# Selective state-space block, rotary attention and two routed expert layers

A Trainium2 kernel in raw Bass, and a series of changes to it. Each change is traced through the code, then its result is given.

The kernel gives each engine its own instruction queue and orders the queues with named semaphores that count completed instructions. The state-space part runs 32 steps, 16 states for each half of 2048 tokens: ACT writes exponentials into PSUM banks 0 to 3, Pool forms the products `ssm_dBu`, and DVE runs the scan and weighs its result with C. PE spreads rows of `bc_parts` into banks 4 and 5 for that weighing and accumulates y in banks 6 and 7, while ACT saves the last column of each first-half scan in `ssm_carry`. In attention, DVE reduces score tiles held in a ring of three PSUM banks to row maxima, and PE may refill a bank only after `s1_read` has counted its reader. Layer norms, routing and expert matmuls surround these parts and follow the same scheme of counted increments and waits.

## The inputs

The reference program's inputs, by name, type and shape:

~~~text
L0_attn_x: float32 [1, 2048, 128]
L0_attn_ln_g: float32 [128]
L0_attn_ln_b: float32 [128]
L0_attn_w1_w: float32 [128, 128]
L0_attn_w1_b: float32 [128]
L0_attn_v1_w: float32 [128, 128]
L0_attn_v1_b: float32 [128]
L0_attn_w2_w: float32 [128, 128]
L0_attn_w2_b: float32 [128]
L0_attn_conv_w: float32 [128, 1, 3]
L0_attn_A_log: float32 [128, 16]
L0_attn_D_skip: float32 [128]
L0_attn_W_dt: float32 [128, 128]
L0_attn_b_dt: float32 [128]
L0_attn_W_B: float32 [128, 16]
L0_attn_W_C: float32 [128, 16]
L0_ffn_Wr: float32 [128, 8]
L0_ffn_br: float32 [8]
L0_ffn_W1: float32 [8, 128, 512]
L0_ffn_b1: float32 [8, 512]
L0_ffn_W2: float32 [8, 512, 128]
L0_ffn_b2: float32 [8, 128]
L0_c: float32 [1, 128]
L0_wmod: float32 [128, 768]
L1_attn_Wq: float32 [128, 128]
L1_attn_bq: float32 [128]
L1_attn_Wk: float32 [128, 128]
L1_attn_bk: float32 [128]
L1_attn_Wv: float32 [128, 128]
L1_attn_bv: float32 [128]
L1_attn_Wo: float32 [128, 128]
L1_attn_bo: float32 [128]
L1_ffn_router_w: float32 [8, 128]
L1_ffn_w1: float32 [8, 128, 512]
L1_ffn_w2: float32 [8, 512, 128]
L1_c: float32 [1, 128]
L1_wmod: float32 [128, 768]
~~~

## The kernel

This version passes the check below. Parts that the changes do not touch are left out, as marked.

~~~python
from contextlib import ExitStack
import numpy as np
import concourse.bass as bass
from concourse import mybir
F32 = mybir.dt.float32
BF16 = mybir.dt.bfloat16
ALU = mybir.AluOpType
ACT = mybir.ActivationFunctionType
AX = mybir.AxisListType
D = 128
L = 2048
C = 512
NC = L // C
TILES = L // 128
TPC = C // 128
HALF = L // 2
NS = 16
B_RING = 4
DA_BANK, C_BANK, Y_BANK = 0, 4, 6
EPS = 1e-5
COLS = ["ln_g", "ln_b", "w1_b", "v1_b", "w2_b", "b_dt", "D_skip", "conv0", "conv1", "conv2",
        "c0", "c1", "bq", "bk", "bo", "part1", "part2"]
COL = {n: i for i, n in enumerate(COLS)}
A_LOG = len(COLS)
NCOLS = A_LOG + NS
MATS = ["mean", "ident", "w1", "v1", "w2", "W_dt", "W_BC", "WqT", "WkT", "WvT", "WoT", "group", "rotate", "bv_rows"]
FIRST_MATS = 4
MAT = {n: i for i, n in enumerate(MATS)}
SA, CA, GA, SB, CB, GB = range(6)
NE = 8
HC = 4
CAP = 308
REP = 128 // NE
EARLY = 2
ROUND_MMS = 5
ROUNDS = 8
I32 = mybir.dt.int32
NH = 16
HD = D // NH
UN = 4
KT = TILES
SCALE = float(HD) ** -0.5
THETA = 10000.0
TWO_MINUS_ONES = float(np.array([0xBF80BF80], np.uint32).view(np.float32)[0])
SHIFT = 2
VM = 32
SPAN = L // HD
STORES = NC + 1
PAIRED = 3 * HD
MAIN = 2 * PAIRED + 2 * HD
EXT = 64
STACK_LOADS = 14
def maxima_order():
    order = []
    for hf in range(2):
        for j in range(TPC):
            for c in range(NC):
                order += [(8 * hf + TPC * side + j, c, side) for side in range(2)]
    return order
MAXIMA = maxima_order()
SN = len(MAXIMA)
RING = 3
LEAD = 4
ROW0_AFTER = 10
ENTRIES = 2 * KT + 2
def entry(kt, hf, rows=True):
    return 2 * kt + hf + (rows and kt > ROW0_AFTER)
ROW0 = 2 * ROW0_AFTER + 2
ROW1 = ENTRIES - 1
def build(nc, xT_in, cols_in, mats_in, wmod_in, bcsel_in, router_in, digits_in, cos_in, sin_in, spread_in, moe_in, out):
    with ExitStack() as ctx:
        def sb(name, shape, dt=F32):
            return ctx.enter_context(nc.sbuf_tensor(name, shape, dt))
        def phase():
            inner = ExitStack()
            return inner, lambda name, shape, dt=F32: inner.enter_context(nc.sbuf_tensor(name, shape, dt))
        def sem(name):
            return ctx.enter_context(nc.semaphore(name))
        psum = ctx.enter_context(nc.psum_tensor("psum", [128, 8, C], F32))
        def banks(b, n):
            return psum[:, b:b + n, :].rearrange("p b c -> p (b c)")
        cols = sb("cols", [128, NCOLS])
# ... lines 83 to 101 left out
        def col(name):
            return cols[:, COL[name]:COL[name] + 1]
        def mat(name):
            return mats[:, MAT[name], :]
        def modc(layer, j):
            return mod[:, 6 * layer + j:6 * layer + j + 1]
# ... lines 108 to 124 left out
        gates_dram = [nc.dram_tensor(f"gates_dram{n}", (NE, L), F32).ap() for n in range(2)]
# ... lines 126 to 134 left out
        ssm_scope, ssm_sb = phase()
        x1pad = ssm_sb("x1pad", [128, L + 2])
        conv_a = ssm_sb("conv_a", [128, 2, C])
        conv_b = ssm_sb("conv_b", [128, 2, C])
        vT = ssm_sb("vT", [128, L])
        uT = ssm_sb("uT", [128, L])
        dt_x = ssm_sb("dt_x", [128, L])
        dt_z = ssm_sb("dt_z", [128, L])
        dt_w = ssm_sb("dt_w", [128, L])
        dt_ln = ssm_sb("dt_ln", [128, L])
        conv_y, bc_r1, dt_abs, dt_e, dt_r = h0T, normT, dt_z, dt_z, dt_ln
        dtT = ssm_sb("dtT", [128, L])
        dtuT = ssm_sb("dtuT", [128, L])
        bc_p1 = ssm_sb("bc_p1", [128, L], BF16)
        bc_p2 = ssm_sb("bc_p2", [128, L], BF16)
        bc_parts = ssm_sb("bc_parts", [128, L], BF16)
        expA = ssm_sb("expA", [128, NS])
        negA = ssm_sb("negA", [128, NS])
        ssm_b = ssm_sb("ssm_b", [128, B_RING, HALF])
        ssm_dBu = h0T[:].rearrange("p (k t) -> p k t", k=2)
        ssm_h = ssm_sb("ssm_h", [128, 2, HALF])
        ssm_g = ssm_sb("ssm_g", [128, 2, HALF])
        ssm_carry = ssm_sb("ssm_carry", [128, NS])
        yvT = dt_x
        ssm_scope.close()
        moe_scope, moe_sb = phase()
        gate_eq = moe_sb("gate_eq", [128, L])
        gate_rank = moe_sb("gate_rank", [128, L])
        gate_valid = moe_sb("gate_valid", [128, L])
        gate_bc = moe_sb("gate_bc", [128, 2, L])
        hidden = moe_sb("hidden", [128, 2, HC, C])
        gated = moe_sb("gated", [128, 2, C])
        moe_acc = moe_sb("moe_acc", [128, L])
# ... lines 168 to 187 left out
        b_dram = nc.dram_tensor("b_dram", (NS, L), F32).ap()
        attnT = h0T
        q_dram = nc.dram_tensor("q_dram", (128, 3, 2, 2, C), BF16).ap()
        k_dram = nc.dram_tensor("k_dram", (128, 3, L), BF16).ap()
        o_dram = nc.dram_tensor("o_dram", (128, NC, C), F32).ap()
        sums_dram = nc.dram_tensor("sums_dram", (NH, NC, C), F32).ap()
# ... lines 194 to 271 left out
        ms = []
        for layer in range(2):
            m = {n: sem(f"l{layer}_{n}") for n in names}
            m["weights_in"] = [sem(f"l{layer}_weights_in{k}") for k in range(2)]
            m["gates_in"] = [sem(f"l{layer}_gates_in{k}") for k in range(2)]
            ms.append(m)
        block = ctx.enter_context(nc.Block())
        def ln_steps(first, count, *parts):
            for s in range(NC * first, NC * (first + count) + 3):
                for part, behind in parts:
                    if NC * first <= s - behind < NC * (first + count):
                        part(s - behind)
        def chunk(t, c):
            return t[:, c * C:(c + 1) * C]
        def half(t, hf):
            return t[:, hf * HALF:(hf + 1) * HALF]
        def side_rows(side):
            return slice(EXT * side, EXT * (side + 1))
        def load_q(eng, h, u):
            rows, stack = bass.ds(h * HD, HD), q_stack[:, u]
            for side in range(2):
                lo = EXT * side
                every = q_dram[rows, :, side].rearrange("i b f t -> (i b) (f t)")
                eng.dma_start(stack[lo:lo + 2 * PAIRED, 0, :], every.unsqueeze(0).to_broadcast([2, PAIRED, HALF])).then_inc(stack_in[u], 16)
                eng.dma_start(stack[lo + 2 * PAIRED:lo + MAIN, 0, :], q_dram[rows, 0:2, side].rearrange("i b f t -> i b (f t)")).then_inc(stack_in[u], 16)
                eng.dma_start(stack[lo + SHIFT:lo + SHIFT + HD, 1, :], q_dram[rows, 2, side].rearrange("i f t -> i (f t)")).then_inc(stack_in[u], 16)
        def load_k(eng, h, u):
            rows, stack, ext = bass.ds(h * HD, HD), k_stack[:, u, :], k_ext[u // 2][:, u % 2, :]
            for side in range(2):
                lo = EXT * side
                for a in range(3):
                    times = 3 if a < 2 else 2
                    at = lo + a * PAIRED
                    eng.dma_start(stack[at:at + times * HD], k_dram[rows, a, :].unsqueeze(1).to_broadcast([HD, times, L])).then_inc(stack_in[u], 16)
                eng.dma_start(ext[lo + SHIFT:lo + SHIFT + HD], k_dram[rows, 2, :]).then_inc(stack_in[u], 16)
        @block.sync
        def _(sp):
# ... lines 309 to 316 left out
            def ssm_inputs():
                sp.wait_ge(bc_r1_ready, 2)
                sp.dma_start(b_dram, bc_r1[0:NS, :]).then_inc(b_stored, 16)
                sp.wait_ge(b_stored, 16)
# ... lines 321 to 325 left out
            def moe(layer):
                m = ms[layer]
                w1_in, w2_in = moe_in[layer][:2]
                def weights(e, k):
                    at = bass.ds(e, 1)
                    sp.dma_start(w1s[:, k, :], w1_in[at].rearrange("o p f -> (o p) f")).then_inc(m["weights_in"][k], 16)
                    sp.dma_start(w2s[:, k, :, :], w2_in[at].rearrange("o p c d -> (o p) c d")).then_inc(m["weights_in"][k], 16)
                    if layer == 0:
                        b1_in, b2_in = moe_in[layer][2:]
                        sp.dma_start(b1s[:, k, :], b1_in[at].rearrange("o p c -> (o p) c")).then_inc(m["weights_in"][k], 16)
                        sp.dma_start(b2s[:, k, :], b2_in[at].rearrange("o p c -> (o p) c")).then_inc(m["weights_in"][k], 16)
                def gates(e, k):
                    sp.dma_start(gate_bc[:, k, :], gates_dram[layer][bass.ds(e, 1)].rearrange("o t -> (o t)").partition_broadcast(128)).then_inc(m["gates_in"][k], 16)
# ... lines 339 to 342 left out
                if layer == 0:
                    sp.wait_ge(early_copied, NC)
                    weights(EARLY, 0)
                sp.wait_ge(m["rep_ready"] if layer else m["gates_final"], 1)
                final = gates_rep if layer else gate_valid
                sp.dma_start(gates_dram[layer], final[0:128:REP, :]).then_inc(m["gates_stored"], 16)
# ... lines 349 to 377 left out
                def store(u, sums_at, o_at):
                    sp.dma_start(sums_at, o_sb[HD:128:32, u % 2, :]).then_inc(o_stored[u % 2], 16)
                    for j in range(NC):
                        sp.dma_start(o_at(j), o_sb[32 * j:32 * j + HD, u % 2, :]).then_inc(o_stored[u % 2], 16)
# ... lines 382 to 412 left out
        def _(pe):
            mm = nc.tensor.matmul
            def modulation():
                pe.wait_ge(wmod_loaded, 16)
                pe.wait_ge(silu_c_ready, 1)
                for j in range(12):
                    i = mm(psum[:, 7, j:j + 1], wmod[:, j, :], silu_c[:, j // 6:j // 6 + 1],
                           start=True, stop=True)
                i.then_inc(mod_ps_ready, 1)
# ... lines 422 to 442 left out
                def spread_rstd(n):
                    c = n % NC
                    pe.wait_ge(ln_rstd_ready, n + 1)
                    for t in range(TPC):
                        i = mm(psum[:, 4 + c, t * 128:(t + 1) * 128],
                               ln_rstd[:, c % 2, t:t + 1].to_broadcast([128, 128]), mat("ident"), start=True, stop=True)
                    i.then_inc(ln_bc_ready, 1)
                ln_steps(first, len(sources), (var, 2), (spread_rstd, 3), (mean, 0))
            def ssm_inputs():
# ... lines 452 to 456 left out
                for c in range(NC):
                    pe.wait_ge(x1_ready, c + 1)
                    pe.wait_ge(v_ready, c + 1)
                    pe.wait_ge(u_ready, c + 1)
                    mm(psum[:, c, :], mat("W_dt"), chunk(uT, c), start=True, stop=True).then_inc(dt_ps, 1)
                    mm(psum[:, 4 + c, :], mat("W_BC"), chunk(uT, c), start=True, stop=True).then_inc(bc_ps, 1)
            def ssm_scan():
                def skip(hf):
                    if hf:
                        pe.wait_ge(yv_ready, hf)
                    for j in range(2):
                        mm(psum[:, Y_BANK + j, :], diag_skip[:], chunk(uT, 2 * hf + j),
                           start=True, stop=False, skip_group_check=True)
                def spread_c(n):
                    hf, k = n // NS, n % NS
                    if n:
                        pe.wait_ge(g_ready, n)
                    for j in range(2):
                        at = hf * HALF + j * C
                        i = mm(psum[:, C_BANK + j, :], bcsel[:, NS + k:NS + k + 1].to_broadcast([128, 128]),
                               bc_parts[:, at:at + C], start=True, stop=True)
                    i.then_inc(c_bc_ready, 1)
                def add_y(n):
                    pe.wait_ge(g_ready, n + 1)
                    for j in range(2):
                        i = mm(psum[:, Y_BANK + j, :], mat("ident"), ssm_g[:, n % 2, j * C:(j + 1) * C],
                               start=False, stop=n % NS == NS - 1, skip_group_check=True)
                    i.then_inc(y_added, 1)
                pe.wait_ge(bc_parts_ready, 2)
                pe.wait_ge(bcsel_ready, 1)
                pe.wait_ge(diag_ready, 1)
                spread_c(0)
                skip(0)
                for n in range(2 * NS):
                    if n + 1 < 2 * NS:
                        spread_c(n + 1)
                    add_y(n)
                    if n == NS - 1:
                        skip(1)
            def ssm_out():
                for c in range(NC):
                    pe.wait_ge(yv_ready, c // 2 + 1)
                    if c == 0:
                        pe.wait_ge(g_ready, 2 * NS)
                    mm(psum[:, c, :], mat("w2"), chunk(yvT, c), start=True, stop=True).then_inc(w2_ps, 1)
            def route(layer, done):
# ... lines 503 to 510 left out
            def spread_gates(layer):
                m = ms[layer]
                pe.wait_ge(m["wide_ready"], 1)
                for t in range(TILES):
                    i = mm(psum[:, 4 + t // TPC, (t % TPC) * 128:(t % TPC + 1) * 128],
                           ln_xc[:, t * 128:(t + 1) * 128], mat("ident"), start=True, stop=True)
                i.then_inc(m["rep_ps"], 1)
            def experts(layer):
# ... lines 519 to 521 left out
                def between():
                    done["mms"] += 1
                    if done["mms"] % ROUND_MMS == 0 and done["rounds"] < ROUNDS:
                        pe.wait_ge(m["thr_step"], done["rounds"] * 6 + 3)
                        mm(psum[:, 6, 0:1], mat("group"), thr_f["keep"][:], start=True, stop=True).then_inc(m["thr_counted"], 1)
                        done["rounds"] += 1
                def up(i, k, tb):
                    n = i * 2 * NC + (k * NC + tb)
                    if tb == 0:
                        pe.wait_ge(m["weights_in"][k], (i + 1) * (64 if layer == 0 else 32))
                    for hc in range(HC):
                        between()
# ... lines 534 to 573 left out
                def project(m):
                    c, j = m // 2, m % 2
                    pe.wait_ge(normed_ready, done + c + 1)
                    if m >= 2:
                        pe.wait_ge(qk_raw, m - 1)
                    mm(psum[:, 4 + j, :], mat(("WqT", "WkT")[j]), chunk(normT, c), start=True, stop=True).then_inc(qk_ps, 1)
                def rotate(m):
                    c, j = m // 2, m % 2
                    pe.wait_ge(qk_raw, m + 1)
                    if m >= 2:
                        pe.wait_ge(sin_ready, m - 1)
                    mm(psum[:, 6 + j, :], mat("rotate"), chunk(qkT[j], c), start=True, stop=True).then_inc(rot_ps, 1)
# ... lines 586 to 593 left out
            def attention():
# ... lines 595 to 598 left out
                def ring(hs, u, p):
                    bank = (u + p) % RING
                    if p >= RING:
                        pe.wait_ge(s1_read, hs * SN + (SN + p - RING + 1))
                    else:
                        before = max(q for q in range(SN) if ((u - 1) % UN + q) % RING == bank)
                        pe.wait_ge(s1_read, hs * SN + (before + 1))
                    return psum[:, 4 + bank, :]
                def maxima(hs, u, p, turn=0):
# ... lines 608 to 622 left out
                def scores(u, kt, hf, slot, part, side):
                    k = (k_stack[:, u, :], k_ext[u // 2][:, u % 2, :])[part]
                    at = hf * C
                    return mm(psum[:, 2 * slot + side, :], k[side_rows(side), kt * 128:(kt + 1) * 128],
                              q_stack[side_rows(side), u, part, at:at + C], start=part == 0, stop=part == 1)
# ... lines 628 to 637 left out
                    def ahead(e):
                        d, q = (1, e + LEAD) if e + LEAD < 2 * KT else (2, e + LEAD - 2 * KT)
                        if d > following:
                            return [lambda: None] * 2
                        return [lambda p=p: maxima(h + d, (u + d) % UN, p, turn + (u + d) // UN) for p in (2 * q, 2 * q + 1)]
# ... lines 643 to 698 left out
        def _(act):
            f = nc.scalar.activation
            def modulation():
                act.dma_start(wmod[:], wmod_in).then_inc(wmod_loaded, 16)
                act.wait_ge(params_in, 48)
                f(silu_c[:], cols[:, COL["c0"]:COL["c0"] + 2], ACT.Silu).then_inc(silu_c_ready, 1)
            def layer_norms(first, *results):
                def square(n):
                    c = n % NC
                    act.wait_ge(ln_xc_ready, n + 1)
                    if n >= 2:
                        act.wait_ge(ln_var_ready, n - 1)
                    f(ln_sq[:, c % 2, :], chunk(ln_xc, c), ACT.Square).then_inc(ln_sq_ready, 1)
                def std(n):
                    c = n % NC
# ... lines 714 to 719 left out
                def scaled(n):
                    c = n % NC
                    dst, scale, bias, ready = results[n // NC - first]
                    if n == 0:
                        act.wait_ge(mod_ready, 2)
                    act.wait_ge(ln_xn_ready, n + 1)
                    f(chunk(dst, c), ln_xn[:, c % 2, :], ACT.Identity, scale=scale, bias=bias).then_inc(ready, 1)
                ln_steps(first, len(results), (square, 1), (std, 2), (scaled, 3))
            def ssm_inputs():
# ... lines 729 to 734 left out
                for c in range(NC):
                    act.wait_ge(conv_ready, c + 1)
                    f(chunk(uT, c), chunk(conv_y, c), ACT.Silu).then_inc(u_ready, 1)
                for hf in range(2):
                    act.wait_ge(dt_ps, 2 * hf + 2)
                    f(half(dt_abs, hf), banks(2 * hf, 2), ACT.Abs, bias=col("b_dt")).then_inc(dt_abs_ready, 1)
                    act.wait_ge(bc_ps, 2 * hf + 2)
                    f(half(bc_p1, hf), banks(4 + 2 * hf, 2), ACT.Identity).then_inc(bc_p1_ready, 1)
                f(expA[:], cols[:, A_LOG:A_LOG + NS], ACT.Exp).then_inc(expA_ready, 1)
                for hf in range(2):
                    act.wait_ge(dt_abs_ready, hf + 1)
                    f(half(dt_z, hf), half(dt_abs, hf), ACT.Exp, scale=-1.0).then_inc(dt_z_ready, 1)
                for hf in range(2):
                    act.wait_ge(dt_w_ready, hf + 1)
                    f(half(dt_ln, hf), half(dt_w, hf), ACT.Ln).then_inc(dt_ln_ready, 1)
                    f(half(dt_x, hf), banks(2 * hf, 2), ACT.Relu, bias=col("b_dt")).then_inc(dt_x_ready, 1)
            def ssm_scan():
                act.wait_ge(negA_ready, 1)
                act.wait_ge(dt_x_ready, 2)
                def decay(n):
                    hf, k = n // NS, n % NS
                    if k == 0:
                        act.wait_ge(dt_ready, hf + 1)
                    f(banks(DA_BANK + 2 * (n % 2), 2), half(dtT, hf), ACT.Exp, scale=negA[:, k:k + 1]).then_inc(dA_ready, 1)
                def keep(n):
                    f(ssm_carry[:, n:n + 1], ssm_h[:, n % 2, HALF - 1:HALF], ACT.Identity).then_inc(carry_done, 1)
                for n in range(2 * NS + 2):
                    if n >= 2:
                        act.wait_ge(scan_done, n - 1)
                    if n < 2 * NS:
                        decay(n)
                    if 2 <= n < NS + 2:
                        keep(n - 2)
            def ssm_out():
                act.wait_ge(mod_ready, 2)
                for c in range(NC):
                    act.wait_ge(w2_ps, c + 1)
                    if c >= 2:
                        act.wait_ge(ln_in_ready, NC + c - 1)
                    f(proj_o[:, c % 2, :], psum[:, c, :], ACT.Identity, bias=gated_w2b[:],
                      scale=modc(0, GA)).then_inc(w2_o_ready, 1)
            def route(layer):
                m = ms[layer]
                act.wait_ge(m["route_step"], 3)
                f(rt["prob"][:], rt["logit"][:], ACT.Exp).then_inc(m["exp_ready"], 1)
            def experts(layer):
                m = ms[layer]
                act.sem_inc(m["hid_ready"], HC)
                def hid(i, k, tb):
                    n = i * 2 * NC + (k * NC + tb)
                    act.wait_ge(m["out_ps"], n + 1)
                    for hc in range(HC):
# ... lines 787 to 789 left out
                        else:
                            f(hidden[:, tb % 2, hc, :], psum[:, hc, :], ACT.Gelu).then_inc(m["hid_ready"], 1)
                def keep(n):
                    k, tb = n // NC, n % NC
                    act.wait_ge(m["out_ps"], n + 3)
                    f(chunk(early_out[:, k, :], tb), psum[:, 4 + tb % 2, :], ACT.Identity, bias=b2s[:, k, :]).then_inc(early_copied, 1)
                for n in range(2 * NC):
                    hid(0, n // NC, n % NC)
                    if n == 1:
                        act.wait_ge(m["rep_ps"], 1)
                        f(gates_rep[:], banks(4, 4), ACT.Identity).then_inc(m["rep_ready"], 1)
                    elif n and layer == 0:
                        keep(n - 2)
# ... lines 803 to 809 left out
            def attention_inputs():
                def raw(m):
                    c, j = m // 2, m % 2
                    act.wait_ge(qk_ps, m + 1)
                    f(chunk(qkT[j], c), psum[:, 4 + j, :], ACT.Identity, bias=col(("bq", "bk")[j])).then_inc(qk_raw, 1)
                def hi(m):
                    c, j = m // 2, m % 2
                    act.wait_ge(roped, m + 1)
                    f(chunk(qk_parts[j][:, 0, :], c), chunk(qkT[j], c), ACT.Identity).then_inc(hi_ready, 1)
                def mid(m):
                    c, j = m // 2, m % 2
                    act.wait_ge(rest_ready, m + 1)
                    f(chunk(qk_parts[j][:, 1, :], c), qk_rest[:, m % 2, :], ACT.Identity).then_inc(mid_ready, 1)
                raw(0)
                raw(1)
# ... lines 825 to 831 left out
            def attention():
# ... lines 833 to 839 left out
                def row(u, hf, g, slot):
                    act.wait_ge(s2_ps, g + 1)
                    for side in range(2):
                        at = slice(EXT * side, EXT * side + SHIFT)
                        i = f(q_stack[at, u, 1, hf * C:(hf + 1) * C], psum[at, 2 * slot + side, :], ACT.Identity)
                    i.then_inc(p_ready, 1)
                def exponentials(h, kt, hf, rows=True):
                    n = entry(kt, hf, rows)
                    slot = n % 2
                    act.wait_ge(s2_ps, h * ENTRIES + (n + 3))
                    if hf == 0:
                        act.wait_ge(pv_done, h * KT + (kt + 1))
                    f(probs[:, kt % 4, hf * HALF:(hf + 1) * HALF], banks(2 * slot, 2), ACT.Exp, scale=SCALE).then_inc(p_ready, 1)
                def head(h, u, turn, following=True):
                    for kt in range(KT):
# ... lines 855 to 864 left out
                    act.wait_ge(o_stored[u % 2], turn * (16 * STORES * UN // 2) + 16 * STORES * (u // 2 + 1))
                    f(o_sb[:, u % 2, :], psum[:, 7, :], ACT.Identity).then_inc(o_copied, 1)
                for hf in range(2):
                    row(0, hf, hf, hf)
# ... lines 869 to 875 left out
            def attention_out():
                for c in range(NC):
                    act.wait_ge(wo_ps, c + 1)
                    if c >= 2:
                        act.wait_ge(ln_in_ready, 3 * NC + c - 1)
                    f(proj_o[:, c % 2, :], psum[:, 4 + c, :], ACT.Identity, bias=gated_bo[:],
                      scale=modc(1, GA)).then_inc(wo_o_ready, 1)
# ... lines 883 to 893 left out
            attention_out()
            layer_norms(4, (normT, modc(1, CB), modc(1, SB), normed_ready))
            route(1)
            experts(1)
        @block.gpsimd
        def _(pool):
            g = nc.gpsimd
            def ssm_inputs():
                for hf in range(2):
                    pool.wait_ge(bc_r1_ready, hf + 1)
                    g.tensor_copy(half(bc_p2, hf), half(bc_r1, hf)).then_inc(bc_p2_ready, 1)
            def ssm_scan():
                for n in range(2 * NS):
                    hf = n // NS
                    if n % NS == 0:
                        pool.wait_ge(dtu_ready, hf + 1)
                    pool.wait_ge(b_in[n % B_RING], 16 * (n // B_RING + 1))
                    if n >= 2:
                        pool.wait_ge(scan_done, n - 1)
                    g.tensor_tensor(ssm_dBu[:, n % 2, :], half(dtuT, hf), ssm_b[:, n % B_RING, :], ALU.mult).then_inc(dBu_ready, 1)
            def experts(layer):
                m = ms[layer]
                def add(n, tb, gated_sem, value):
                    pool.wait_ge(gated_sem, value)
                    pool.wait_ge(m["acc_done"], n + 2)
                    g.tensor_tensor(chunk(moe_acc, tb), chunk(moe_acc, tb), gated[:, tb % 2, :],
                                    ALU.add).then_inc(m["acc_done"], 1)
                if layer == 0:
                    pool.sem_inc(m["acc_done"], 2 + NC)
                    for n in range(NC, EARLY * NC):
                        add(n, n % NC, early_gated, n + 1)
                else:
                    pool.sem_inc(m["acc_done"], 1)
                    pool.wait_ge(ln_in_ready, 2 * NC * (layer + 1))
                    g.memset(moe_acc[:], 0.0).then_inc(m["acc_done"], 1)
                with pool.Fori(0 if layer else 1, NE // 2) as i:
# ... lines 930 to 933 left out
            def attention_inputs():
                pool.wait_ge(ln_in_ready, 3 * NC)
                pool.wait_ge(tables_in, 48)
                for m in range(2 * NC):
                    c, j = m // 2, m % 2
                    pool.wait_ge(qk_raw, m + 1)
                    if m >= 2:
                        pool.wait_ge(roped, m - 1)
                    g.tensor_tensor(rope_cos[:, m % 2, :], chunk(qkT[j], c), chunk(cosT, c), ALU.mult).then_inc(cos_ready, 1)
                pool.wait_ge(ln_xn_ready, 4 * NC)
                for t in k_ext:
                    g.memset(t.bitcast(F32), 0.0).then_inc(stack_zeroed, 1)
                g.memset(q_stack[:, :, 1, :].bitcast(F32), 0.0).then_inc(stack_zeroed, 1)
                for side in range(2):
                    for n, t in enumerate(k_ext):
                        pool.wait_ge(stack_zeroed, 3)
                        if side or n:
                            pool.wait_ge(stacks_clear, 2 * side + n)
                        g.memset(t[EXT * side:EXT * side + SHIFT].bitcast(F32), TWO_MINUS_ONES).then_inc(stacks_clear, 1)
                pool.wait_ge(stacks_clear, 4)
                g.memset(no_shift[:], 0.0).then_inc(v_pad, 1)
                g.memset(v_head[:], 0.0).then_inc(v_pad, 1)
                g.memset(v_all[:, :, :, HD:HD + 1], 1.0).then_inc(v_pad, 1)
            def attention():
                pool.wait_ge(v_pad, 3)
                pool.wait_ge(v_all_ready, TILES)
                def head_values(h, u):
                    g.tensor_copy(v_head[:, u, :, 0:HD + 1], v_all[:, :, bass.ds(h, 1), :].rearrange("p k o d -> p k (o d)")).then_inc(v_head_ready, 1)
                def row_maxima(hs, hf):
                    n = hs * 2 + (hf + 1)
                    tiles = slice(8 * hf, 8 * hf + 8)
                    pool.wait_ge(row_max_ready, n)
                    if not (isinstance(hs, int) and hs == 0):
                        pool.wait_ge(s2_ps, hs * ENTRIES + (2 - ENTRIES))
                    g.tensor_tensor(max_parts[:, tiles, 0:1], row_max[:, tiles, :], no_shift[:], ALU.add).then_inc(max_hi_ready, 1)
                    pool.wait_ge(max_hi_ready, n)
                    g.tensor_tensor(max_parts[:, tiles, 1:2], row_max[:, tiles, :], max_parts[:, tiles, 0:1], ALU.subtract).then_inc(max_parts_ready, 1)
                def head(h, u, more=True):
                    for hf in range(2):
                        row_maxima(h, hf)
                    if more:
                        if not isinstance(h, int) or h >= 2:
                            pool.wait_ge(pv_done, h * KT + (4 - KT))
                        head_values(h + 2, (u + 2) % UN)
                for u in range(2):
# ... lines 979 to 993 left out
        def _(dve):
            v = nc.vector
            def constants():
                v.memset(eps_col[:], EPS).then_inc(constants_ready, 1)
                v.memset(x1pad[:, 0:1], 0.0).then_inc(pad_ready, 1)
                v.memset(x1pad[:, L + 1:L + 2], 0.0).then_inc(pad_ready, 1)
                dve.wait_ge(params_in, 48)
                v.tensor_copy(ident_b[:], mat("ident")).then_inc(constants_ready, 1)
                v.tensor_copy(bcsel[:], bcsel_f[:]).then_inc(bcsel_ready, 1)
                v.tensor_scalar(diag_skip[:], mat("ident"), col("D_skip"), None, ALU.mult).then_inc(diag_ready, 1)
            def modulation():
# ... lines 1005 to 1016 left out
                dve.wait_ge(mod_step, 5)
                v.scalar_tensor_tensor(gates, size, 0.25, sign, ALU.max, ALU.mult).then_inc(mod_step, 1)
                dve.wait_ge(mod_step, 6)
                v.tensor_tensor(gated_bo[:], col("bo"), modc(1, GA), ALU.mult).then_inc(mod_ready, 1)
                v.tensor_tensor(gated_w2b[:], col("w2_b"), modc(0, GA), ALU.mult).then_inc(mod_ready, 1)
            def layer_norms(first, *sources):
                def centre(n):
                    c = n % NC
                    dve.wait_ge(ln_mean_ready, n + 1)
                    if n // NC > first:
                        dve.wait_ge(ln_xn_ready, n - NC + 1)
                    v.tensor_tensor(chunk(ln_xc, c), chunk(sources[n // NC - first], c), psum[:, c, :], ALU.subtract).then_inc(ln_xc_ready, 1)
                    if n == 1:
                        modulation()
                def rstd(n):
                    c = n % NC
                    dve.wait_ge(ln_std_ready, n + 1)
                    if n >= 2:
                        dve.wait_ge(ln_bc_ready, n - 1)
                    v.reciprocal(ln_rstd[:, c % 2, :], ln_std[:, c % 2, :]).then_inc(ln_rstd_ready, 1)
# ... lines 1037 to 1045 left out
            def ssm_inputs():
                dve.wait_ge(pad_ready, 2)
                for c in range(NC):
                    s, at = c % 2, c * C
                    dve.wait_ge(x1_ready, min(c + 2, NC))
                    v.tensor_scalar(conv_a[:, s, :], x1pad[:, at:at + C], col("conv0"), None, ALU.mult).then_inc(conv_step, 1)
                    dve.wait_ge(conv_step, 2 * c + 1)
# ... lines 1053 to 1057 left out
                for hf in range(2):
                    dve.wait_ge(bc_p1_ready, hf + 1)
                    v.scalar_tensor_tensor(half(bc_r1, hf), half(bc_p1, hf), col("part1"), banks(4 + 2 * hf, 2),
                                           ALU.mult, ALU.add).then_inc(bc_r1_ready, 1)
                dve.wait_ge(expA_ready, 1)
                v.tensor_scalar(negA[:], expA[:], -1.0, None, ALU.mult).then_inc(negA_ready, 1)
                for hf in range(2):
                    dve.wait_ge(dt_z_ready, hf + 1)
                    v.tensor_scalar(half(dt_w, hf), half(dt_z, hf), 1.0, None, ALU.add).then_inc(dt_w_ready, 1)
                for hf in range(2):
                    dve.wait_ge(dt_w_ready, hf + 1)
                    v.scalar_tensor_tensor(half(dt_e, hf), half(dt_w, hf), 1.0, half(dt_z, hf),
                                           ALU.subtract, ALU.subtract).then_inc(dt_e_ready, 1)
                for hf in range(2):
                    dve.wait_ge(bc_p2_ready, hf + 1)
                    dve.wait_ge(bc_r1_ready, hf + 1)
                    v.scalar_tensor_tensor(half(bc_parts, hf), half(bc_p2, hf), col("part2"), half(bc_r1, hf),
                                           ALU.mult, ALU.add).then_inc(bc_parts_ready, 1)
                    dve.wait_ge(dt_e_ready, hf + 1)
                    dve.wait_ge(dt_ln_ready, hf + 1)
                    v.tensor_tensor(half(dt_r, hf), half(dt_ln, hf), half(dt_e, hf), ALU.subtract).then_inc(dt_r_ready, 1)
                    dve.wait_ge(dt_r_ready, hf + 1)
                    dve.wait_ge(dt_x_ready, hf + 1)
                    v.tensor_tensor(half(dtT, hf), half(dt_x, hf), half(dt_r, hf), ALU.add).then_inc(dt_ready, 1)
                    dve.wait_ge(dt_ready, hf + 1)
                    v.tensor_tensor(half(dtuT, hf), half(dtT, hf), half(uT, hf), ALU.mult).then_inc(dtu_ready, 1)
            def ssm_scan():
                def scan(n):
                    hf, k = n // NS, n % NS
                    dve.wait_ge(dBu_ready, n + 1)
                    dve.wait_ge(dA_ready, n + 1)
                    if n >= 2:
                        dve.wait_ge(g_ready, n - 1)
                        dve.wait_ge(carry_done, min(n - 1, NS))
                    v.tensor_tensor_scan(ssm_h[:, n % 2, :], banks(DA_BANK + 2 * (n % 2), 2), ssm_dBu[:, n % 2, :],
                                         ssm_carry[:, k:k + 1] if hf else 0.0,
                                         ALU.mult, ALU.add).then_inc(scan_done, 1)
                def weigh(n):
                    dve.wait_ge(c_bc_ready, n + 1)
                    dve.wait_ge(scan_done, n + 1)
                    if n >= 2:
                        dve.wait_ge(y_added, n - 1)
                    v.tensor_tensor(ssm_g[:, n % 2, :], ssm_h[:, n % 2, :], banks(C_BANK, 2), ALU.mult).then_inc(g_ready, 1)
                def gate(hf):
                    dve.wait_ge(y_added, NS * (hf + 1))
                    v.tensor_tensor(half(yvT, hf), banks(Y_BANK, 2), half(vT, hf), ALU.mult).then_inc(yv_ready, 1)
                scan(0)
                for n in range(2 * NS):
                    if n + 1 < 2 * NS:
                        scan(n + 1)
                    if n == NS:
                        gate(0)
                    weigh(n)
                gate(1)
            def residual(ready):
                for c in range(NC):
                    dve.wait_ge(ready, c + 1)
                    v.tensor_tensor(chunk(xT, c), chunk(xT, c), proj_o[:, c % 2, :], ALU.add).then_inc(ln_in_ready, 1)
            def route(layer):
                m = ms[layer]
                steps = [0]
                def step(i):
                    steps[0] += 1
                    i.then_inc(m["route_step"], 1)
                    dve.wait_ge(m["route_step"], steps[0])
                def wide(t):
                    return t[:].unsqueeze(2).to_broadcast([128, TILES, NE])
                def each(t):
                    return t.unsqueeze(1).to_broadcast([128, TILES, NE])
# ... lines 1127 to 1138 left out
                def best(src, top, out):
                    step(v.tensor_reduce(rs[top][:], rt[src][:], AX.X, ALU.max))
                    step(v.tensor_tensor(rt["eq"][:], rt[src][:], wide(rs[top]), ALU.is_equal))
                    step(v.tensor_tensor(rt["eq"][:], rt["eq"][:], each(expert_no), ALU.mult))
                    step(v.tensor_reduce(rs["no"][:], rt["eq"][:], AX.X, ALU.min))
                    step(v.tensor_tensor(rt[out][:], wide(rs["no"]), each(expert_no), ALU.is_equal))
# ... lines 1145 to 1154 left out
            def keep_capacity():
# ... lines 1156 to 1158 left out
                with dve.Fori(0, ROUNDS) as r:
# ... lines 1160 to 1163 left out
                    v.tensor_scalar(gate_eq[:], gates_rep[:], thr["try"][:].bitcast(F32), None, ALU.is_ge,
                                    ALU.add, accum_out=thr_f["count"][:]).then_inc(thr_count_done, 1)
                    dve.wait_ge(thr_count_done, r + 1)
                    v.tensor_scalar(thr_f["keep"][:], thr_f["count"][:], CAP - 0.5, None, ALU.is_ge).then_inc(m["thr_step"], 1)
                    dve.wait_ge(m["thr_counted"], r + 1)
                    v.tensor_scalar(thr["add"][:], psum[:, 6, 0:1], -1.0, digit_size[:, at], ALU.add, ALU.mult).then_inc(m["thr_step"], 1)
# ... lines 1170 to 1172 left out
                base = [ROUNDS * 6 + 1]
                def step(i):
                    base[0] += 1
                    i.then_inc(m["thr_step"], 1)
                    dve.wait_ge(m["thr_step"], base[0])
# ... lines 1178 to 1217 left out
            def attention_inputs():
                dve.wait_ge(tables_in, 48)
                def rope(m):
                    c, j = m // 2, m % 2
                    dve.wait_ge(rot_ps, m + 1)
                    v.tensor_tensor(rope_sin[:, m % 2, :], psum[:, 6 + j, :], chunk(sinT, c), ALU.mult).then_inc(sin_ready, 1)
                    dve.wait_ge(sin_ready, m + 1)
                    dve.wait_ge(cos_ready, m + 1)
                    v.tensor_tensor(chunk(qkT[j], c), rope_cos[:, m % 2, :], rope_sin[:, m % 2, :], ALU.add).then_inc(roped, 1)
                def rest(m):
                    c, j = m // 2, m % 2
                    if m >= 2:
                        dve.wait_ge(lo_ready, m - 1)
                    dve.wait_ge(hi_ready, m + 1)
                    dve.wait_ge(roped, m + 1)
                    v.tensor_tensor(qk_rest[:, m % 2, :], chunk(qkT[j], c), chunk(qk_parts[j][:, 0, :], c), ALU.subtract).then_inc(rest_ready, 1)
                def low(m):
                    c, j = m // 2, m % 2
                    dve.wait_ge(mid_ready, m + 1)
                    dve.wait_ge(rest_ready, m + 1)
                    v.tensor_tensor(chunk(qk_parts[j][:, 2, :], c), qk_rest[:, m % 2, :], chunk(qk_parts[j][:, 1, :], c), ALU.subtract).then_inc(lo_ready, 1)
                for m in range(2 * NC + 2):
                    if m < 2 * NC:
# ... lines 1241 to 1252 left out
            def attention():
                dve.sem_inc(s1_read, SN)
                dve.sem_inc(max_parts_ready, 2)
                def row_maxima(hs, hf):
                    tiles = slice(8 * hf, 8 * hf + 8)
                    dve.wait_ge(s1_read, hs * SN + (SN + SN // 2 * (hf + 1)))
                    dve.wait_ge(max_parts_ready, hs * 2 + (hf + 1))
                    v.tensor_reduce(row_max[:, tiles, 0], tile_max[:, tiles, :], AX.X, ALU.max).then_inc(row_max_ready, 1)
                def head(hs, u):
                    for p in range(SN):
                        qt, c, _ = MAXIMA[p]
                        bank = 4 + (u + p) % RING
                        dve.wait_ge(s1_ps, hs * SN + (p + 1))
                        v.tensor_reduce(tile_max[:, qt, c:c + 1], psum[:, bank, :], AX.X, ALU.max).then_inc(s1_read, 1)
                        if p == SN // 2 + 1:
                            row_maxima(hs, 0)
                    row_maxima(hs, 1)
                with dve.Fori(0, NH // UN) as i:
                    for u in range(UN):
                        head(i * UN + u, u)
                dve.wait_ge(o_in, 32)
                for k in range(2):
                    dve.wait_ge(o_stored[k], 16 * STORES * (1 + NH // 2))
                v.reciprocal(sums[:], sums[:]).then_inc(inv_ready, 1)
                for c in range(NC):
                    dve.wait_ge(inv_ps, c + 1)
# ... lines 1279 to 1295 left out
def kernel(**inputs):
# ... lines 1297 to 1305 left out
    angles = np.tile(np.repeat(np.arange(L, dtype=np.float32)[:, None] * inv_freq[None, :], 2, axis=1), (1, NH)).T
# ... lines 1307 to 1347 left out
    ins = {k: nc.dram_tensor(k, a.shape, mybir.dt.from_np(a.dtype), kind="ExternalInput").ap() for k, a in arrays.items()}
    moe_in = [[ins.pop(n) for n in e] for e in expert_arrays]
    out = nc.dram_tensor("outT", (128, L), F32, kind="ExternalOutput").ap()
# ... lines 1351 to 1354 left out
~~~

## The check

Each version is built for the chip and then run in the instruction-level simulator with its race detector on. The run must end, and the outputs must be finite and agree with the reference within bounds. A version can fail by a data race (a PSUM bank conflict among them), a semaphore race, a deadlock, NaN or inf, wrong values, a read of memory that it has not written, or a refusal by the build. The simulator fills memory that was never written with NaN and refuses most reads of bytes that still belong to an earlier tile.

## Change 1, to the kernel above

~~~diff
--- before.py
+++ after.py
@@ -16,6 +16,7 @@
 HALF = L // 2
 NS = 16
 B_RING = 4
+SECOND_HALF = (4, 7, 10)
 DA_BANK, C_BANK, Y_BANK = 0, 4, 6
 EPS = 1e-5
 COLS = ["ln_g", "ln_b", "w1_b", "v1_b", "w2_b", "b_dt", "D_skip", "conv0", "conv1", "conv2",
@@ -152,7 +153,8 @@
         negA = ssm_sb("negA", [128, NS])
         ssm_b = ssm_sb("ssm_b", [128, B_RING, HALF])
         ssm_dBu = h0T[:].rearrange("p (k t) -> p k t", k=2)
-        ssm_h = ssm_sb("ssm_h", [128, 2, HALF])
+        ssm_h_pair = ssm_sb("ssm_h", [128, 2, HALF])
+        ssm_h = [ssm_h_pair[:, 0, :], ssm_h_pair[:, 1, :], dt_w[:, 0:HALF]]
         ssm_g = ssm_sb("ssm_g", [128, 2, HALF])
         ssm_carry = ssm_sb("ssm_carry", [128, NS])
         yvT = dt_x
@@ -469,6 +471,8 @@
                            start=True, stop=False, skip_group_check=True)
                 def spread_c(n):
                     hf, k = n // NS, n % NS
+                    if k == 0:
+                        pe.wait_ge(bc_parts_ready, hf + 1)
                     if n:
                         pe.wait_ge(g_ready, n)
                     for j in range(2):
@@ -757,14 +761,14 @@
                         act.wait_ge(dt_ready, hf + 1)
                     f(banks(DA_BANK + 2 * (n % 2), 2), half(dtT, hf), ACT.Exp, scale=negA[:, k:k + 1]).then_inc(dA_ready, 1)
                 def keep(n):
-                    f(ssm_carry[:, n:n + 1], ssm_h[:, n % 2, HALF - 1:HALF], ACT.Identity).then_inc(carry_done, 1)
+                    f(ssm_carry[:, n:n + 1], ssm_h[n % 3][:, HALF - 1:HALF], ACT.Identity).then_inc(carry_done, 1)
                 for n in range(2 * NS + 2):
                     if n >= 2:
                         act.wait_ge(scan_done, n - 1)
+                    if 2 <= n < NS + 2:
+                        keep(n - 2)
                     if n < 2 * NS:
                         decay(n)
-                    if 2 <= n < NS + 2:
-                        keep(n - 2)
             def ssm_out():
                 act.wait_ge(mod_ready, 2)
                 for c in range(NC):
@@ -903,8 +907,22 @@
                     pool.wait_ge(bc_r1_ready, hf + 1)
                     g.tensor_copy(half(bc_p2, hf), half(bc_r1, hf)).then_inc(bc_p2_ready, 1)
             def ssm_scan():
+                def second_half(step):
+                    if step == 0:
+                        pool.wait_ge(dt_e_ready, 2)
+                        pool.wait_ge(dt_ln_ready, 2)
+                        g.tensor_tensor(half(dt_r, 1), half(dt_ln, 1), half(dt_e, 1), ALU.subtract).then_inc(dt_r_ready, 1)
+                    elif step == 1:
+                        pool.wait_ge(dt_r_ready, 2)
+                        pool.wait_ge(dt_x_ready, 2)
+                        g.tensor_tensor(half(dtT, 1), half(dt_x, 1), half(dt_r, 1), ALU.add).then_inc(dt_ready, 1)
+                    else:
+                        pool.wait_ge(dt_ready, 2)
+                        g.tensor_tensor(half(dtuT, 1), half(dtT, 1), half(uT, 1), ALU.mult).then_inc(dtu_ready, 1)
                 for n in range(2 * NS):
                     hf = n // NS
+                    if n in SECOND_HALF:
+                        second_half(SECOND_HALF.index(n))
                     if n % NS == 0:
                         pool.wait_ge(dtu_ready, hf + 1)
                     pool.wait_ge(b_in[n % B_RING], 16 * (n // B_RING + 1))
@@ -1068,28 +1086,31 @@
                     dve.wait_ge(dt_w_ready, hf + 1)
                     v.scalar_tensor_tensor(half(dt_e, hf), half(dt_w, hf), 1.0, half(dt_z, hf),
                                            ALU.subtract, ALU.subtract).then_inc(dt_e_ready, 1)
+                dve.wait_ge(dt_e_ready, 1)
+                dve.wait_ge(dt_ln_ready, 1)
+                v.tensor_tensor(half(dt_r, 0), half(dt_ln, 0), half(dt_e, 0), ALU.subtract).then_inc(dt_r_ready, 1)
+                dve.wait_ge(dt_r_ready, 1)
+                dve.wait_ge(dt_x_ready, 1)
+                v.tensor_tensor(half(dtT, 0), half(dt_x, 0), half(dt_r, 0), ALU.add).then_inc(dt_ready, 1)
+                dve.wait_ge(dt_ready, 1)
+                v.tensor_tensor(half(dtuT, 0), half(dtT, 0), half(uT, 0), ALU.mult).then_inc(dtu_ready, 1)
                 for hf in range(2):
                     dve.wait_ge(bc_p2_ready, hf + 1)
                     dve.wait_ge(bc_r1_ready, hf + 1)
                     v.scalar_tensor_tensor(half(bc_parts, hf), half(bc_p2, hf), col("part2"), half(bc_r1, hf),
                                            ALU.mult, ALU.add).then_inc(bc_parts_ready, 1)
-                    dve.wait_ge(dt_e_ready, hf + 1)
-                    dve.wait_ge(dt_ln_ready, hf + 1)
-                    v.tensor_tensor(half(dt_r, hf), half(dt_ln, hf), half(dt_e, hf), ALU.subtract).then_inc(dt_r_ready, 1)
-                    dve.wait_ge(dt_r_ready, hf + 1)
-                    dve.wait_ge(dt_x_ready, hf + 1)
-                    v.tensor_tensor(half(dtT, hf), half(dt_x, hf), half(dt_r, hf), ALU.add).then_inc(dt_ready, 1)
-                    dve.wait_ge(dt_ready, hf + 1)
-                    v.tensor_tensor(half(dtuT, hf), half(dtT, hf), half(uT, hf), ALU.mult).then_inc(dtu_ready, 1)
             def ssm_scan():
                 def scan(n):
                     hf, k = n // NS, n % NS
                     dve.wait_ge(dBu_ready, n + 1)
                     dve.wait_ge(dA_ready, n + 1)
-                    if n >= 2:
-                        dve.wait_ge(g_ready, n - 1)
-                        dve.wait_ge(carry_done, min(n - 1, NS))
-                    v.tensor_tensor_scan(ssm_h[:, n % 2, :], banks(DA_BANK + 2 * (n % 2), 2), ssm_dBu[:, n % 2, :],
+                    if n == 2:
+                        dve.wait_ge(dt_e_ready, 2)
+                        dve.wait_ge(dt_ln_ready, 2)
+                    if n >= 3:
+                        dve.wait_ge(g_ready, n - 2)
+                        dve.wait_ge(carry_done, min(n - 2, NS))
+                    v.tensor_tensor_scan(ssm_h[n % 3], banks(DA_BANK + 2 * (n % 2), 2), ssm_dBu[:, n % 2, :],
                                          ssm_carry[:, k:k + 1] if hf else 0.0,
                                          ALU.mult, ALU.add).then_inc(scan_done, 1)
                 def weigh(n):
@@ -1097,7 +1118,7 @@
                     dve.wait_ge(scan_done, n + 1)
                     if n >= 2:
                         dve.wait_ge(y_added, n - 1)
-                    v.tensor_tensor(ssm_g[:, n % 2, :], ssm_h[:, n % 2, :], banks(C_BANK, 2), ALU.mult).then_inc(g_ready, 1)
+                    v.tensor_tensor(ssm_g[:, n % 2, :], ssm_h[n % 3], banks(C_BANK, 2), ALU.mult).then_inc(g_ready, 1)
                 def gate(hf):
                     dve.wait_ge(y_added, NS * (hf + 1))
                     v.tensor_tensor(half(yvT, hf), banks(Y_BANK, 2), half(vT, hf), ALU.mult).then_inc(yv_ready, 1)
~~~

The change adds dt_w[:, 0:HALF] as a third ssm_h slot, moves keep before decay, computes the second half of dt_r, dtT and dtuT on Pool inside ssm_scan, and adds a bc_parts_ready wait in spread_c. Two things are to be checked: whether all reads of dt_w[:, 0:HALF] precede scan(2), and whether second_half's waits are all satisfied without depending on its own later increments.

`half(dt_w, 0)` has two readers: ACT's `ACT.Ln` instruction, counted by dt_ln_ready, and DVE's dt_e instruction, counted by dt_e_ready. `scan(2)`, the first to write that slot, waits for 2 on both, so both reads have completed. From n = 3, `scan(n)` waits for g_ready n - 2 and carry_done min(n - 2, NS). `scan(5)`, the next user of the slot, therefore follows `weigh(2)` and `keep(2)`. `scan(16 + k)` needs k + 1 carries and has min(14 + k, 16), which suffices up to k = 15.

DVE produces the first halves in ssm_inputs, bringing dt_r_ready, dt_ready and dtu_ready to 1, which releases Pool at n = 0 and ACT's `decay(0)`. At n = 4 `second_half` needs only ssm_inputs results and makes dt_r_ready 2. At n = 7 it needs that 2 and dt_x_ready 2, and makes dt_ready 2. At n = 10 it needs that 2 and makes dtu_ready 2. The decay, product and scan of steps below 16 use first halves alone, so none of them asks for more than 1 of these counts, and `decay(16)` and Pool's n = 16 find 2.

Verdict: it passes the check.

Result: the version passed the check.

## Change 2, on top of change 1

~~~diff
--- before.py
+++ after.py
@@ -486,7 +486,7 @@
                         i = mm(psum[:, Y_BANK + j, :], mat("ident"), ssm_g[:, n % 2, j * C:(j + 1) * C],
                                start=False, stop=n % NS == NS - 1, skip_group_check=True)
                     i.then_inc(y_added, 1)
-                pe.wait_ge(bc_parts_ready, 2)
+                pe.wait_ge(bc_r1_ready, 2)
                 pe.wait_ge(bcsel_ready, 1)
                 pe.wait_ge(diag_ready, 1)
                 spread_c(0)
~~~

The change replaces the wait for bc_parts_ready at the head of ssm_scan on PE with a wait for bc_r1_ready, keeping the per-half wait in spread_c. Two things are to be checked: whether spread_c reads each half of bc_parts only after it is written, and whether all reads of the W_BC results in the Y_BANK banks have ended before skip(0) writes there.

DVE writes `half(bc_parts, 0)` and then `half(bc_parts, 1)`, each raising bc_parts_ready by 1 on completion. `spread_c(n)` reads columns `hf * HALF + j * C` for j of 0 and 1, that is 0 to 1023 for n below 16 and 1024 to 2047 from n = 16. Its k == 0 branch waits for 1 at n = 0 and for 2 at n = 16, and the other steps stand behind those waits on the PE queue. While DVE still writes the second half, PE reads only the first, and the columns are disjoint.

PE puts the W_BC results in bank 4 + c, so c = 2 and c = 3 fill banks 6 and 7, which are Y_BANK and its neighbour. ACT reads them for bc_p1 and raises bc_p1_ready to 2. DVE waits for that 2, reads `banks(4 + 2 * hf, 2)` with hf = 1 into bc_r1, and raises bc_r1_ready to 2. That count therefore covers both readers of banks 6 and 7. `skip(0)` stands behind `pe.wait_ge(bc_r1_ready, 2)`, so its matmuls with `start=True` overwrite data already consumed.

Verdict: it passes the check.

Result: the version passed the check.

## Change 3, on top of change 2

~~~diff
--- before.py
+++ after.py
@@ -471,8 +471,6 @@
                            start=True, stop=False, skip_group_check=True)
                 def spread_c(n):
                     hf, k = n // NS, n % NS
-                    if k == 0:
-                        pe.wait_ge(bc_parts_ready, hf + 1)
                     if n:
                         pe.wait_ge(g_ready, n)
                     for j in range(2):
~~~

The change removes from spread_c the wait for bc_parts_ready at k == 0, leaving the bc_r1_ready wait at the head of ssm_scan on PE. Two things are to be checked: whether all reads of the W_BC results in banks 4 to 7 precede the writes by spread_c(0) and skip(0), and whether each half of bc_parts is written before spread_c reads it.

Banks 4 to 7 hold the W_BC results, read by ACT into bc_p1 and by DVE into bc_r1. DVE waits for bc_p1_ready hf + 1 before each of its reads, so `pe.wait_ge(bc_r1_ready, 2)` covers all four reads, and the banks are free for `spread_c(0)` and `skip(0)`.

`spread_c(0)` reads `bc_parts[:, at:at + C]` at columns 0 and 512. With n = 0 the g_ready wait is skipped, so only the head of ssm_scan precedes it. bcsel_ready and diag_ready come from DVE's `constants`, which stands ahead of ssm_inputs on the DVE queue, so they are earlier than bc_r1.

After its second bc_r1 instruction DVE still has negA, two dt_w, two dt_e, then dt_r, dtT and dtuT for the first half: eight instructions before bc_parts. The dt_r one also waits for dt_ln_ready, an ACT Ln that itself follows dt_w. PE has finished its W_BC matmuls and goes on once bc_r1_ready is 2. Its first matmul reads bc_parts columns that have never been written.

Verdict: it reads memory that it has not written, or goes out of bounds.

Result: the version read memory that it had not written, or went out of bounds.

~~~text
RuntimeError: Attempt to read data for sbuf tensor bc_parts (id: 74) accessed memory that's uninitialized
~~~
